# A change to a kernel

A Trainium2 kernel in raw Bass. Each change is traced through the code before it is run; then its result is given, and at the end why.

## The inputs

From the reference program:

~~~python
kernel_name = 'mk_gps_d1_gnn_r32_6d92fe'
~~~

The reference program's inputs, by name, type and shape:

~~~text
x: float32 [625, 1024]
src: int32 [10000]
dst: int32 [10000]
L0_gnn_W: float32 [4, 1024, 256]
L0_gnn_a_l: float32 [4, 256]
L0_gnn_a_r: float32 [4, 256]
L0_mix_w_qkv: float32 [1024, 3072]
L0_mix_w_o: float32 [1024, 1024]
L0_ffn_weight: float32 [1024, 1024]
L0_ffn_bias: float32 [1024]
~~~

## The kernel

This version passes the check below. Parts that the changes do not touch are left out, as marked.

~~~python
import concourse.bass as bass
from concourse import mybir
from contextlib import ExitStack
def gps_layer(nc, x, edges, a_lr, weights, ffn_weights, bias, out):
    f32, f32r, bf16 = mybir.dt.float32, mybir.dt.float32r, mybir.dt.bfloat16
    f16, i16, i32, fp8 = mybir.dt.float16, mybir.dt.int16, mybir.dt.int32, mybir.dt.float8e4
    ALU, ACT = mybir.AluOpType, mybir.ActivationFunctionType
    AX = mybir.AxisListType
    ds = bass.ds
    N, D = x.shape
    P = 125
    NT = N // P
    KT = D // 128
    HEADS, F = 4, 256
    CH = 512
    DK, PAIR = 64, 128
    NPAIR = D // PAIR
    HP = NPAIR // 2
    E = edges.shape[1]
    ET = E // P
    SEG = ET // NT
    RING = SEG // 2
    STATS_AT = [0, 1, 2, 3, 5, 6, 6, 7, 7]
    QUAD = 4
    HALF = (N + 1) // 2 + 1
    NPAD = 2 * ((N + 1) // 2)
    BASE = 4096
    GROUP_SEGS = [(0, 1), (2, 3), (4,)]
    NG = len(GROUP_SEGS)
    assert max(len(g) for g in GROUP_SEGS) * SEG * P < BASE and NT * P == N and ET * P == E
    MAGIC = 12582912.0
    NEG = -1.0e38
    NEG_FLOOR = -4.0e37
    SLOPE, LN_EPS, DEN_EPS = 0.2, 1e-5, 1e-6
    Z_CH, KV_CH, Q_CH = 2, 4, 2
    RQ = (Z_CH + KV_CH) * KT
    UPS = 2 * NT
    NU = D // CH * KT
    ctx = ExitStack()
    with ctx:
        base = (nc.sbuf_base + 31) // 32 * 32
        AREA = 60480
        RAW, WHI, WLO = 126016, 134208, 142400
        KVO, CNT, MSK, ELB, GAT = 150592, 154752, 161024, 167296, 172320
        PHI, TERN, TMP, FRAW, IOTA, END = 174752, 184992, 193184, 203424, 207520, 208800
        ctx.enter_context(nc.sbuf_tensor("arena", [128, END], mybir.dt.uint8))
        def at(name, shape, dtype, offset):
            return nc.alloc_sbuf_tensor_at(name, shape, dtype, offset=base + offset)
        def sb(name, shape, dtype=f32):
            return ctx.enter_context(nc.sbuf_tensor(name, shape, dtype))
# ... lines 51 to 53 left out
        z_hi = at("z_hi", [P, NT, D], f32r, AREA)
        z_lo = at("z_lo", [P, NT, D], f32r, AREA + 20480)
# ... lines 56 to 61 left out
        alr = at("alr", [P, 2, D], f32, AREA + 48512)
# ... lines 63 to 76 left out
        el_rows = at("el_rows", [P, 2, N], f32, ELB)
        q_t = at("q_t", [128, NPAIR, N], f32, CNT)
        packed = at("packed", [P, NG, NT, HALF], f32, GAT)
        score = at("score", [P, 2, N], f32, GAT)
        exp_a = at("exp_a", [P, N], f32, GAT + 5024)
        exp_b = at("exp_b", [P, N], f32, GAT + 7552)
        prob = at("prob", [P, 2, N], f32, GAT + 10080)
        pt_hi = at("pt_hi", [P, NT, P], f32r, GAT + 15104)
        pt_lo = at("pt_lo", [P, NT, P], f32r, GAT + 17632)
        diag = at("diag", [P, 2, NT, P], f32, GAT + 10080)
        junk = at("junk", [P, F], f32, GAT)
        centred = at("centred", [P, NT, D], f32, RAW)
        phi_q = at("phi_q", [P, NT, CH], f32, PHI)
        f_raw = at("f_raw", [128, 2, CH], f32, FRAW)
        above = at("above", [128, 2, CH], fp8, IOTA)
        bias_sb = at("bias_sb", [P, D], f32, PHI)
        quant_t = at("quant_t", [128, 2, KT, 128], bf16, PHI + 4096)
        tmp = at("tmp", [P, NT, CH], f32, TMP)
        unpack = at("unpack", [P, NT, HALF], f32, TMP)
        rows = at("rows", [P, 2, D], f32, TMP)
        iota = at("iota", [P, NPAD], f16, IOTA)
        ident = sb("ident", [128, 128])
        ones = sb("ones", [128, 128])
# ... lines 100 to 103 left out
        elr = sb("elr", [P, NT, 2 * HEADS])
        sm = sb("sm", [P, UPS, 6])
        ssum = sb("ssum", [P, UPS])
        rsum = sb("rsum", [P, UPS])
        den = sb("den", [P, 2, 2 * NPAIR])
        amax = sb("amax", [P, NT + 1])
        gmax = sb("gmax", [1, 1])
        abs_sum = sb("abs_sum", [128, NU + 1])
        scales = sb("scales", [128, 8])
        ps = ctx.enter_context(nc.psum_tensor("ps", [128, 8, 512], f32))
        pt_ps = ps[:, 5:7, :].rearrange("p b (c q) -> p (b c) q", q=128)
        AGG = 7
        def sem(name):
            return ctx.enter_context(nc.semaphore(name))
        edges_in, alr_in, bias_in = sem("edges_in"), sem("alr_in"), sem("bias_in")
        row_t_in = sem("row_t_in")
        x_in = [sem(f"x_in{t}") for t in range(NT)]
        raw_in = [sem(f"raw_in{s}") for s in range(QUAD)]
        f_in = [sem(f"f_in{s}") for s in range(2)]
        consts = sem("consts")
# ... lines 124 to 128 left out
        ln_a, ln_std = sem("ln_a"), sem("ln_std")
        row_mid, row_ready, row_t = sem("row_mid"), sem("row_ready"), sem("row_t")
        act_ready = sem("act_ready")
        up = sem("up")
        w_hi_ready, w_ready = sem("w_hi_ready"), sem("w_ready")
        w_used = sem("w_used")
        proj_done = sem("proj_done")
        z_hi_ready, z_used = sem("z_hi_ready"), sem("z_used")
        el = sem("el")
        el_ps, el_free = sem("el_ps"), sem("el_free")
        st = sem("st")
        exps = sem("exps")
        pr = sem("pr")
        pt_done, pt_hi_ready, pt_ready = sem("pt_done"), sem("pt_hi_ready"), sem("pt_ready")
        agg_done, agg_free = sem("agg_done"), sem("agg_free")
        rs = sem("rs")
        kq_copy, kq_min, kq_exp, kq_ready = sem("kq_copy"), sem("kq_min"), sem("kq_exp"), sem("kq_ready")
        ones_v, kv_done, kv_free = sem("ones_v"), sem("kv_done"), sem("kv_free")
        qt_done, qt_free = sem("qt_done"), sem("qt_free")
        f_abs, fscale, fs_ps = sem("f_abs"), sem("fscale"), sem("fs_ps")
        f_above, f_tern = sem("f_above"), sem("f_tern")
        num_done, at_v, attn_ready = sem("num_done"), sem("at_v"), sem("attn_ready")
        attn_t, attn_hi, attn_lo = sem("attn_t"), sem("attn_hi"), sem("attn_lo")
        wo_done, x1, centred_in = sem("wo_done"), sem("x1"), sem("centred_in")
        gm, gm_ps = sem("gm"), sem("gm_ps")
        quant, quant_ps, quant_ready = sem("quant"), sem("quant_ps"), sem("quant_ready")
        biased, ffn_done, y_ready, stored = sem("biased"), sem("ffn_done"), sem("y_ready"), sem("stored")
        X1S = 14
        LNS = 10
        ELS = 4
        EL0 = 1 + Z_CH * NT * ELS
        QT_STEP = 2 * KT - NT
        TERN_FIRST = 6
        NUNIT = HEADS * NT
        UNIT_STEPS = [5, 6, 7, 9, 10, 11, 12, 13, 14, 15]
        EL_STEP = 3
        def unit(u):
            return u // NT, u % NT
        def stream_q(i):
            return RQ + i if i < QUAD else RQ + QUAD + 2 * (i - QUAD) + 1
        def stream_o(i):
            return RQ + QUAD + 2 * i if i < NU - QUAD else RQ + NU + i
        NSTREAM = RQ + 2 * NU
        EARLY = RQ + QUAD
        block = ctx.enter_context(nc.Block())
        @block.sync
        def _(sp):
            sp.dma_start(edge_i[:], edges.rearrange("a (p t) -> p a t", p=P)).then_inc(edges_in, 16)
            for t in range(NT):
                sp.dma_start(x_sb[:, t, :], x[t * P:(t + 1) * P, :]).then_inc(x_in[t], 16)
            for s in range(QUAD):
                sp.dma_start(w_raw[:, s, :], weights[s]).then_inc(raw_in[s], 16)
            sp.dma_start(alr[:], bass.AP(a_lr.tensor, 0, [[0, P], [1, 2 * D]])).then_inc(alr_in, 16)
            def load_quad(q):
                for s in range(QUAD):
                    sp.wait_ge(w_ready, q * QUAD + (s + 1 - QUAD))
                    sp.dma_start(w_raw[:, s, :], weights[ds(q * QUAD + s, 1)].rearrange("a p n -> p (a n)"))\
                      .then_inc(raw_in[s], 16)
            for s in range(2):
                sp.dma_start(f_raw[:, s, :], ffn_weights[s]).then_inc(f_in[s], 16)
            with sp.Fori(1, NU // 2) as h:
                for s in range(2):
                    sp.wait_ge(f_abs, h * 2 + (s - 1))
                    sp.dma_start(f_raw[:, s, :], ffn_weights[ds(h * 2 + s, 1)].rearrange("a p n -> p (a n)"))\
                      .then_inc(f_in[s], 16)
            for s in range(2):
                sp.wait_ge(f_abs, NU + s - 1)
                sp.dma_start(f_raw[:, s, :], ffn_weights[s]).then_inc(f_in[s], 16)
            QA = EARLY // QUAD + 1
            with sp.Fori(1, QA) as q:
                load_quad(q)
            with sp.Fori(QA, NSTREAM // QUAD) as q:
                load_quad(q)
                for s in range(2):
                    u = (q - QA) * 2 + (s + 2)
                    sp.wait_ge(f_tern, u - 1)
                    sp.dma_start(f_raw[:, s, :], ffn_weights[ds(u, 1)].rearrange("a p n -> p (a n)"))\
                      .then_inc(f_in[s], 16)
            for u in range(2 + 2 * (NSTREAM // QUAD - QA), NU):
                sp.wait_ge(f_tern, u - 1)
                sp.dma_start(f_raw[:, u % 2, :], ffn_weights[u]).then_inc(f_in[u % 2], 16)
            sp.wait_ge(qt_done, 2 * NT)
            sp.dma_start(bias_sb[:], bass.AP(bias.tensor, 0, [[0, P], [1, D]])).then_inc(bias_in, 16)
            for t in range(NT):
                for c in range(2):
                    sp.wait_ge(y_ready, 2 * t + c + 1)
                    sp.dma_start(out[t * P:(t + 1) * P, c * CH:(c + 1) * CH],
                                 x_sb[:, t, c * CH:(c + 1) * CH]).then_inc(stored, 16)
            sp.wait_ge(stored, 16 * 2 * NT)
        @block.gpsimd
        def _(pool):
            pool.iota(iota[:], [[1, NPAD]], base=0, channel_multiplier=0,
                      allow_small_or_imprecise_dtypes=True).then_inc(consts, 1)
            pool.memset(zeros[:], 0.0).then_inc(consts, 1)
            pool.memset(ones[:], 1.0).then_inc(consts, 1)
            pool.memset(ident[:], 0.0).then_inc(consts, 1)
            pool.wait_ge(consts, 4)
            pool.affine_select(out=ident[:], in_=ident[:], compare_op=ALU.not_equal, fill=1.0, base=0,
                               pattern=[[-1, 128]], channel_multiplier=1).then_inc(consts, 1)
            pool.memset(kv_blocks[:], 0.0).then_inc(kv_zero, 1)
            def lo_quad(q):
                for s in range(QUAD):
                    pool.wait_ge(w_hi_ready, q * QUAD + (s + 1))
                    pool.tensor_tensor(w_lo[:, s, :], w_raw[:, s, :], w_hi[:, s, :].bitcast(f32),
                                       ALU.subtract).then_inc(w_ready, 1)
            lo_quad(0)
            for t in range(NT):
                for b in range(2):
                    pool.wait_ge(row_t_in, 2 * t + b + 1)
                    sl = (slice(None), slice(4 * b, 4 * b + 4), slice(t * P, (t + 1) * P))
                    pool.tensor_tensor(act_lo[sl], row_t_sb[:, b, :, :], act_hi[sl].bitcast(f32),
                                       ALU.subtract).then_inc(act_ready, 1)
            with pool.Fori(1, EARLY // QUAD) as q:
                lo_quad(q)
            def lo_q(i):
                pool.wait_ge(w_hi_ready, stream_q(i) + 1)
                pool.tensor_tensor(w_lo[:, i % QUAD, :], w_raw[:, stream_q(i) % QUAD, :],
                                   w_hi[:, i % QUAD, :].bitcast(f32), ALU.subtract).then_inc(w_ready, 1)
            def lo_o(i):
                c, k = i // KT, i % KT
                pool.wait_ge(w_hi_ready, stream_o(i) + 1)
                pool.tensor_tensor(wo_lo[:, k, c * CH:(c + 1) * CH], w_raw[:, stream_o(i) % QUAD, :],
                                   wo_hi[:, k, c * CH:(c + 1) * CH].bitcast(f32),
                                   ALU.subtract).then_inc(w_ready, 1)
# ... lines 253 to 261 left out
        def _(act):
            def hi_unit(slot):
                act.activation(w_hi[:, slot, :], w_raw[:, slot, :], ACT.Copy).then_inc(w_hi_ready, 1)
            def row(t):
                act.wait_ge(ln_a, LNS * t + 5)
                act.activation(ln[:, t, 1:2], ln[:, t, 0:1], ACT.Sqrt).then_inc(ln_std, 1)
                if t >= 2:
                    act.wait_ge(row_t, 2 * (t - 1))
                act.activation(rows[:, t % 2, :], x_sb[:, t, :], ACT.Identity, bias=ln[:, t, 7:8]).then_inc(row_mid, 1)
                act.wait_ge(row_mid, t + 1)
                act.wait_ge(ln_a, LNS * (t + 1))
                act.activation(rows[:, t % 2, :], rows[:, t % 2, :], ACT.Identity, scale=ln[:, t, 6:7])\
                   .then_inc(row_ready, 1)
            def split_rows(t):
                for b in range(2):
                    src = pt_ps[:, 4 * b:4 * b + 4, :P]
                    act.wait_ge(row_t, 2 * t + b + 1)
                    act.activation(act_hi[:, 4 * b:4 * b + 4, t * P:(t + 1) * P], src, ACT.Copy)
                    if t >= 1:
                        act.wait_ge(act_ready, 2 * (t - 1) + b + 1)
                    act.activation(row_t_sb[:, b, :, :], src, ACT.Copy).then_inc(row_t_in, 1)
            def copy_counts(g):
                for nt in range(NT):
                    act.wait_ge(count_done, g * NT + nt + 1)
                    act.activation(packed[:, g, nt, :], ps[:P, nt, :HALF], ACT.Copy).then_inc(bank_free, 1)
            def abs_of(pair):
                for u in (2 * pair, 2 * pair + 1):
                    act.wait_ge(f_in[u % 2], 16 * (u // 2 + 1))
                    act.activation(f_raw[:, u % 2, :], f_raw[:, u % 2, :], ACT.Abs,
                                   accum_out=abs_sum[:, u:u + 1]).then_inc(f_abs, 1)
            row(0)
            for s in range(QUAD):
# ... lines 294 to 307 left out
            copy_counts(2)
            def step_split(ci, k, q):
                s = k % QUAD
                act.wait_ge(raw_in[s], q * 16 + 16)
                if k < KT - 1:
                    act.wait_ge(w_used, ci * (KT - 1) + (k + 1))
                else:
                    act.wait_ge(proj_done, ci * NT + NT)
                hi_unit(s)
            with act.Fori(0, Z_CH) as c:
                for k in range(KT - 1):
                    step_split(c, k, c * 2 + (k // QUAD + 1))
                for nt in range(NT):
                    act.wait_ge(proj_done, c * NT + (nt + 1))
                    act.wait_ge(z_used, c * NT + (nt + 1))
                    act.activation(tmp[:, nt, :], ps[:P, nt, :], ACT.Copy).then_inc(bank_free, 1)
                step_split(c, KT - 1, c * 2 + 2)
                for nt in range(NT):
                    act.wait_ge(bank_free, (c + NG) * NT + (nt + 1))
                    act.activation(z_hi[:, nt, ds(c * CH, CH)], tmp[:, nt, :], ACT.Copy).then_inc(z_hi_ready, 1)
            def phi(dst, ci, round_, between=None):
                def exp(nt):
                    act.wait_ge(kq_min, round_ * NT + (nt + 1))
                    act.activation(dst[:, nt, :], dst[:, nt, :], ACT.Exp).then_inc(kq_exp, 1)
                for nt in range(NT):
                    act.wait_ge(proj_done, ci * NT + (nt + 1))
                    act.wait_ge(kq_ready, round_ * NT + (nt + 1))
                    act.activation(tmp[:, nt, :], ps[:P, nt, :], ACT.Copy).then_inc(bank_free, 1)
                    if nt >= 1:
                        exp(nt - 1)
                if between:
                    between()
                exp(NT - 1)
            def exps_of(u, un):
                b = u % 2
                act.wait_ge(st, un * 6 + 6)
                act.wait_ge(pr, un * 2 + 1)
                act.activation(exp_a[:], score[:, b, :], ACT.Exp, bias=sm[:, u, 2:3]).then_inc(exps, 1)
                act.activation(exp_b[:], score[:, b, :], ACT.Exp, bias=sm[:, u, 3:4], scale=SLOPE).then_inc(exps, 1)
            with act.Fori(0, 2) as j:
                for g in range(2 * KT):
                    if g == EL_STEP + 1:
                        for a in range(2):
                            act.wait_ge(el_ps, j * 2 + (a + 1))
                            act.activation(el_rows[:, a, :].rearrange("p (c q) -> p c q", q=P),
                                           pt_ps[:P, 0:NT, :P], ACT.Copy).then_inc(el_free, 1)
                        exps_of(0, j * UPS)
                    if g in UNIT_STEPS:
                        u = UNIT_STEPS.index(g)
                        act.wait_ge(pt_done, j * UPS + (u + 1))
                        act.wait_ge(agg_done, j * UPS + (u + 1))
                        act.activation(pt_hi[:], pt_ps[:P, 0:NT, :P], ACT.Copy).then_inc(pt_hi_ready, 1)
                        if u + 1 < UPS:
                            exps_of(u + 1, j * UPS + (u + 1))
                    def split():
                        ci = j * 2 + (Z_CH + g // KT)
                        step_split(ci, g % KT, ci * 2 + (g % KT // QUAD + 1))
                    if g == KT - 1:
                        phi(k_sb, j * 2 + Z_CH, j, split)
                    elif g == 2 * KT - 1:
                        for nt in range(NT):
                            act.wait_ge(proj_done, (j * 2 + (Z_CH + 1)) * NT + (nt + 1))
                            act.wait_ge(ones_v, 1)
                            act.wait_ge(kv_done, j * 2 + 1)
                            act.activation(v_sb[:, nt, :, 0:PAIR],
                                           ps[:P, nt, :].rearrange("p (r f) -> p r f", f=PAIR),
                                           ACT.Copy).then_inc(bank_free, 1)
                        split()
                    else:
                        split()
            def hi_at(dst, pos):
                act.wait_ge(raw_in[pos % QUAD], 16 * (pos // QUAD + 1))
                act.activation(dst, w_raw[:, pos % QUAD, :], ACT.Copy).then_inc(w_hi_ready, 1)
            def hi_q(i):
                ci, k = Z_CH + KV_CH + i // KT, i % KT
                if i + QUAD < NU:
                    if k < KT - 1:
                        act.wait_ge(w_used, ci * (KT - 1) + k + 1)
                    else:
                        act.wait_ge(proj_done, ci * NT + NT)
                    hi_at(w_hi[:, i % QUAD, :], stream_q(i + QUAD))
            def copy_q_t(i):
                c, t = i // NT, i % NT
                act.wait_ge(qt_done, i + 1)
                act.activation(q_t[:, HP * c:HP * c + HP, t * P:(t + 1) * P],
                               pt_ps[:, 4 * (i % 2):4 * (i % 2) + 4, :P], ACT.Copy).then_inc(qt_free, 1)
            act.wait_ge(agg_done, NUNIT + 1)
            act.wait_ge(kv_done, 2 * 2 + 1)
            for i in range(NU):
                ci = Z_CH + KV_CH + i // KT
                hi_at(wo_hi[:, i % KT, i // KT * CH:(i // KT + 1) * CH], stream_o(i))
                if i % KT == KT - 1:
                    phi(phi_q, ci, 2 + i // KT, lambda: hi_q(i))
                else:
                    hi_q(i)
                if i >= QT_STEP:
                    copy_q_t(i - QT_STEP)
            for i in range(NT, 2 * NT):
                copy_q_t(i)
            def second_ln(t):
                act.wait_ge(x1, X1S * t + 7)
                act.activation(centred[:, t, :], x_sb[:, t, :], ACT.Identity, bias=ln[:, t, 7:8]).then_inc(centred_in, 1)
                act.activation(ln[:, t, 1:2], ln[:, t, 0:1], ACT.Sqrt).then_inc(ln_std, 1)
            for t in range(NT):
                for b in range(2):
                    act.wait_ge(attn_t, 2 * t + b + 1)
                    act.activation(act_hi[:, 4 * b:4 * b + 4, t * P:(t + 1) * P],
                                   ps[:, 4 + b, :].rearrange("p (c q) -> p c q", q=128)[:, :, :P],
                                   ACT.Copy).then_inc(attn_hi, 1)
                if t >= 1:
                    second_ln(t - 1)
            second_ln(NT - 1)
            for t in range(NT):
                for b in range(2):
# ... lines 422 to 424 left out
                    act.activation(quant_t[:, t % 2, 4 * b:4 * b + 4, :P],
                                   ps[:, 6 + b, :].rearrange("p (c q) -> p c q", q=128)[:, :, :P],
                                   ACT.Copy, bias=-MAGIC).then_inc(quant_ready, 1)
        @block.vector
        def _(dve):
            def rstd_step(i, c, signal, n):
# ... lines 431 to 434 left out
                elif i == 1:
                    dve.tensor_tensor(c[:, 3:4], c[:, 2:3], c[:, 2:3], ALU.mult).then_inc(signal, 1)
                elif i == 2:
                    dve.tensor_tensor(c[:, 4:5], c[:, 3:4], c[:, 0:1], ALU.mult).then_inc(signal, 1)
                elif i == 3:
                    dve.tensor_scalar(c[:, 5:6], c[:, 4:5], -0.5, 1.5, ALU.mult, ALU.add).then_inc(signal, 1)
# ... lines 441 to 451 left out
            def onehots(n, s):
                dve.wait_ge(oh_used, n * SEG + (s + 1))
                dve.tensor_scalar(onehot_dst[:, s % RING, :], iota[:], dst_f[:, ds(n * SEG + s, 1)], None,
                                  ALU.is_equal).then_inc(oh_ready, 1)
                dve.tensor_scalar(onehot_src[:, s % RING, :], iota[:, :HALF], src_half[:, ds(n * SEG + s, 1)],
                                  src_worth[:, ds(n * SEG + s, 1)], ALU.is_equal, ALU.mult).then_inc(oh_ready, 1)
# ... lines 458 to 475 left out
            def segment(n, rows_at):
                for s in range(SEG):
                    steps = [(t, i) for t, first in rows_at for i, at_ in enumerate(STATS_AT) if first + at_ == s]
                    for t, step in steps:
                        if step == 2:
                            dve.wait_ge(ln_a, t * LNS + 2)
                    onehots(n, s)
                    for t, step in steps:
                        statistics(t, step)
# ... lines 485 to 487 left out
            segment(NT - 1, [])
            dve.wait_ge(f_abs, NU)
            dve.reduce_sum(abs_sum[:, NU:NU + 1], abs_sum[:, :NU], axis=AX.X).then_inc(fscale, 1)
            dve.wait_ge(row_t, 2 * NT)
            ups = 0
            dve.wait_ge(bank_free, NG * NT)
            for g in range(NG):
                pk, un, cs = packed[:, g, :, :], unpack[:], csum[:]
                dve.tensor_scalar(un, pk, -BASE / 2.0 + 48.0, 1.0 / BASE, ALU.add, ALU.mult).then_inc(up, 1)
                ups += 1
                dve.wait_ge(up, ups)
                dve.tensor_scalar(un, un, MAGIC, MAGIC, ALU.add, ALU.subtract).then_inc(up, 1)
                ups += 1
                dve.wait_ge(up, ups)
                dve.scalar_tensor_tensor(pk, un, -float(BASE), pk, ALU.mult, ALU.add).then_inc(up, 1)
                if g == 0:
                    dve.tensor_copy(cs, un).then_inc(up, 1)
# ... lines 505 to 516 left out
                              packed[:, NG - 1, :, :NPAD // 2], ALU.add).then_inc(up, 1)
            ups += 1
            dve.wait_ge(up, ups)
            dve.tensor_scalar(no_edge[:], counts[:], 0.0, NEG, ALU.is_equal, ALU.mult).then_inc(up, 1)
            ups += 1
            dve.wait_ge(up, ups)
            dve.sem_inc(z_used, NT)
            dve.wait_ge(alr_in, 16)
            dve.sem_inc(el, 1)
            with dve.Fori(0, Z_CH) as c:
                for nt in range(NT):
                    for a in range(2):
                        for side in range(2):
                            if a == 0 and side == 0:
                                dve.wait_ge(bank_free, (c + NG) * NT + (nt + 1))
                            dve.wait_ge(el, (c * NT + nt) * ELS + (2 * a + side + 1))
                            dve.scalar_tensor_tensor(
                                out=junk[:], in0=tmp[:, nt, a * F:(a + 1) * F], scalar=1.0,
                                in1=alr[:, side, ds(c * CH + a * F, F)], op0=ALU.mult, op1=ALU.mult,
                                accum_out=elr[:, nt, ds(c * 2 + (side * HEADS + a), 1)]).then_inc(el, 1)
                    dve.wait_ge(el, (c * NT + nt) * ELS + (ELS + 1))
                    dve.wait_ge(z_hi_ready, c * NT + (nt + 1))
                    dve.tensor_tensor(z_lo[:, nt, ds(c * CH, CH)], tmp[:, nt, :],
                                      z_hi[:, nt, ds(c * CH, CH)].bitcast(f32), ALU.subtract).then_inc(z_used, 1)
            dve.wait_ge(z_used, (1 + Z_CH) * NT)
            dve.wait_ge(fs_ps, 1)
            dve.tensor_scalar(scales[:, 0:1], ps[:, 7, 0:1], 1.0 / (D * D), None, ALU.mult).then_inc(fscale, 1)
            dve.wait_ge(fscale, 2)
            dve.tensor_scalar(scales[:, 1:2], scales[:, 0:1], 0.5, None, ALU.mult).then_inc(fscale, 1)
            dve.tensor_scalar(scales[:, 2:3], scales[:, 0:1], -0.5, None, ALU.mult).then_inc(fscale, 1)
            dve.wait_ge(fscale, 4)
            dve.sem_inc(kq_ready, NT)
            dve.memset(v_sb[:, :, :, PAIR:PAIR + 1], 1.0).then_inc(ones_v, 1)
            dve.sem_inc(pr, 1)
            def phi(dst, round_, ci):
                def end(nt):
                    dve.wait_ge(kq_exp, round_ * NT + (nt + 1))
                    dve.scalar_tensor_tensor(dst[:, nt, :], tmp[:, nt, :], 1.0, dst[:, nt, :],
                                             ALU.add, ALU.max).then_inc(kq_ready, 1)
                for nt in range(NT):
                    dve.wait_ge(bank_free, (ci + NG) * NT + (nt + 1))
                    dve.tensor_scalar(dst[:, nt, :], tmp[:, nt, :], 0.0, None, ALU.min).then_inc(kq_min, 1)
                    if nt >= 1:
                        end(nt - 1)
                end(NT - 1)
            def scores(u, j):
                a, dt = unit(u)
                un = j * UPS + u
                er = sm[:, u, 5:6]
                s0 = un * 6
                dve.tensor_scalar(er, elr[:, dt, ds(j * 2 + (HEADS + a), 1)], 0.0, None, ALU.add).then_inc(st, 1)
                dve.tensor_tensor_reduce(
                    out=score[:, u % 2, :], in0=no_edge[:, dt, :N],
                    in1=el_rows[:, a, :], scale=1.0, scalar=2 * NEG,
                    op0=ALU.add, op1=ALU.max, accum_out=sm[:, u, 0:1]).then_inc(st, 1)
                dve.wait_ge(st, s0 + 2)
                dve.tensor_scalar(sm[:, u, 1:2], sm[:, u, 0:1], er, NEG_FLOOR, ALU.add, ALU.max).then_inc(st, 1)
                dve.wait_ge(st, s0 + 3)
                dve.scalar_tensor_tensor(sm[:, u, 4:5], sm[:, u, 1:2], SLOPE, sm[:, u, 1:2],
                                         ALU.mult, ALU.max).then_inc(st, 1)
                dve.wait_ge(st, s0 + 4)
                dve.tensor_tensor(sm[:, u, 2:3], er, sm[:, u, 4:5], ALU.subtract).then_inc(st, 1)
                dve.scalar_tensor_tensor(sm[:, u, 3:4], er, SLOPE, sm[:, u, 4:5],
                                         ALU.mult, ALU.subtract).then_inc(st, 1)
            def probs(u, j):
                a, dt = unit(u)
                un = j * UPS + u
                dve.wait_ge(exps, un * 2 + 2)
                dve.tensor_tensor(exp_a[:], exp_a[:], exp_b[:], ALU.max).then_inc(pr, 1)
                dve.wait_ge(pr, un * 2 + 2)
                dve.tensor_tensor_reduce(out=prob[:, u % 2, :], in0=exp_a[:], in1=counts[:, dt, :N], scale=1.0,
                                         scalar=0.0, op0=ALU.mult, op1=ALU.add,
                                         accum_out=ssum[:, u:u + 1]).then_inc(pr, 1)
            def take(u, j):
                un = j * UPS + u
                dve.wait_ge(pt_hi_ready, un + 1)
                dve.tensor_tensor(pt_lo[:], pt_ps[:P, 0:NT, :P], pt_hi[:].bitcast(f32),
                                  ALU.subtract).then_inc(pt_ready, 1)
            def add_gat(u, j):
                a, dt = unit(u)
                un = j * UPS + u
                dve.tensor_scalar(rsum[:, u:u + 1], ssum[:, u:u + 1], 1e-30, None, ALU.max).then_inc(rs, 1)
                dve.wait_ge(rs, un * 2 + 1)
                dve.reciprocal(rsum[:, u:u + 1], rsum[:, u:u + 1]).then_inc(rs, 1)
                dve.wait_ge(rs, un * 2 + 2)
                dve.wait_ge(agg_done, un + 2)
                cols = ds(j * 2 * F + a * F, F)
                dve.scalar_tensor_tensor(x_sb[:, dt, cols], ps[:P, AGG, :F], rsum[:, u:u + 1],
                                         x_sb[:, dt, cols], ALU.mult, ALU.add).then_inc(agg_free, 1)
            with dve.Fori(0, 2) as j:
                for a in range(2):
                    for s in range(NT):
                        if a == 0 and s == 0:
                            dve.wait_ge(pr, j * (2 * UPS) + 1)
                        dve.tensor_scalar(diag[:, a, s, :], ident[:P, :P], elr[:, s, ds(j * 2 + a, 1)], None,
                                          ALU.mult).then_inc(el, 1)
                dve.wait_ge(up, ups)
                dve.wait_ge(el_free, j * 2 + 2)
                scores(0, j)
                probs(0, j)
                for u in range(UPS):
                    if UNIT_STEPS[u] == KT + 1:
                        phi(k_sb, j, j * 2 + Z_CH)
                    if u + 1 < UPS:
                        scores(u + 1, j)
                    take(u, j)
                    if u + 1 < UPS:
                        probs(u + 1, j)
                    add_gat(u, j)
                for b in range(2):
                    dve.wait_ge(kv_done, j * 2 + (b + 2))
                    dve.wait_ge(kv_zero, 1)
                    for h in range(2):
                        rws = slice(h * DK, (h + 1) * DK)
                        src = ps[rws, 5 + b, :2 * (PAIR + 1)].rearrange("p (r f) -> p r f", f=PAIR + 1)
                        dst = kv_blocks[rws, ds(j * HP + 2 * b, 2), :]
                        dve.tensor_copy(dst[:, :, h * DK:(h + 1) * DK], src[:, :, h * DK:(h + 1) * DK]).then_inc(kv_free, 1)
                        dve.tensor_copy(dst[:, :, PAIR + h:PAIR + h + 1], src[:, :, PAIR:PAIR + 1]).then_inc(kv_free, 1)
            def ternary(u):
                b, c, k = u % 2, u // KT, u % KT
                dve.wait_ge(f_in[b], 16 * ((NU + u) // 2 + 1))
                if u >= 2:
                    dve.wait_ge(f_tern, u - 1)
                dve.tensor_scalar(above[:, b, :], f_raw[:, b, :], scales[:, 1:2], None, ALU.is_gt,
                                  saturate=False).then_inc(f_above, 1)
                dve.wait_ge(f_above, u + 1)
                dve.scalar_tensor_tensor(tern[:, k, c * CH:(c + 1) * CH], f_raw[:, b, :], scales[:, 2:3],
                                         above[:, b, :], ALU.is_lt, ALU.subtract,
                                         saturate=False).then_inc(f_tern, 1)
            for u in range(TERN_FIRST):
                ternary(u)
# ... lines 648 to 651 left out
            PB = [3, 3, 2]
            def attention(t):
                for b, n in enumerate(PB):
                    dve.wait_ge(num_done, 3 * t + b + 1)
                    src = ps[:P, 5 + b, :n * (PAIR + 2)].rearrange("p (r f) -> p r f", f=PAIR + 2)
                    dve.tensor_scalar(den[:, t % 2, 6 * b:6 * b + 2 * n].rearrange("p (r h) -> p r h", h=2),
                                      src[:, :, PAIR:PAIR + 2], DEN_EPS, None, ALU.add).then_inc(at_v, 1)
                dve.wait_ge(at_v, 4 * t + 3)
                dve.reciprocal(den[:, t % 2, :], den[:, t % 2, :]).then_inc(at_v, 1)
# ... lines 661 to 670 left out
            def attn_split(t):
                for b in range(2):
                    dve.wait_ge(attn_hi, 2 * t + b + 1)
                    sl = (slice(None), slice(4 * b, 4 * b + 4), slice(t * P, (t + 1) * P))
                    dve.tensor_tensor(act_lo[sl], ps[:, 4 + b, :].rearrange("p (c q) -> p c q", q=128)[:, :, :P],
                                      act_hi[sl].bitcast(f32), ALU.subtract).then_inc(attn_lo, 1)
# ... lines 677 to 719 left out
            def quantise(t):
                dve.tensor_scalar(rows[:, t % 2, :], centred[:, t, :], ln[:, t, 5:6], 127.0,
                                  ALU.mult, ALU.min).then_inc(quant, 1)
                dve.wait_ge(quant, 3 + 2 * t + 1)
                dve.tensor_scalar(rows[:, t % 2, :], rows[:, t % 2, :], -128.0, MAGIC, ALU.max, ALU.add).then_inc(quant, 1)
            def finish(t):
                dve.wait_ge(biased, t + 1)
                for c in range(2):
                    dve.wait_ge(ffn_done, 2 * t + c + 1)
                    dve.scalar_tensor_tensor(x_sb[:, t, c * CH:(c + 1) * CH], ps[:P, 2 * (t % 2) + c, :],
                                             scales[:P, 5:6], x_sb[:, t, c * CH:(c + 1) * CH],
                                             ALU.mult, ALU.add).then_inc(y_ready, 1)
# ... lines 732 to 739 left out
        def _(pe):
            def three_pass(dst, a, b, first, last):
                pe.matmul(dst, a[0], b[0], start=first, stop=False)
                pe.matmul(dst, a[0], b[1], start=False, stop=False)
                return pe.matmul(dst, a[1], b[0], start=False, stop=last)
            def row_transposes(n):
                pe.wait_ge(row_ready, n + 1)
                for b in range(2):
                    if n > 0:
                        pe.wait_ge(row_t_in, 2 * (n - 1) + b + 1)
                    for c in range(4):
                        last = pe.transpose(pt_ps[:, 4 * b + c, :P],
                                            rows[:, n % 2, (4 * b + c) * 128:(4 * b + c + 1) * 128], ident[:P, :P])
                    last.then_inc(row_t, 1)
            def count(half, end):
                with pe.Fori(half, end) as q:
                    for s in range(RING):
                        pe.wait_ge(oh_ready, q * (2 * RING) + (2 * s + 2))
                        for nt in range(NT):
                            last = pe.matmul(ps[:P, nt, :HALF], onehot_dst[:, s, nt * P:(nt + 1) * P],
                                             onehot_src[:, s, :], start=False, stop=False)
                        last.then_inc(oh_used, 1)
            pe.sem_inc(oh_used, RING)
            pe.wait_ge(consts, 5)
            for g, segs in enumerate(GROUP_SEGS):
# ... lines 765 to 768 left out
                for n in segs:
# ... lines 770 to 777 left out
                    if n == segs[-1]:
                        for nt in range(NT):
                            pe.matmul(ps[:P, nt, :HALF], zeros[:], iota[:, :HALF], start=False,
                                      stop=True).then_inc(count_done, 1)
            pe.wait_ge(act_ready, 2 * NT)
            def step(ci, k, unit_no, slot):
                pe.wait_ge(w_ready, unit_no)
                for nt in range(NT):
                    if k == 0:
                        pe.wait_ge(bank_free, (ci + NG - 1) * NT + (nt + 1))
                    rws = slice(nt * P, (nt + 1) * P)
                    last = three_pass(ps[:P, nt, :], (act_hi[:, k, rws], act_lo[:, k, rws]),
                                      (w_hi[:, slot, :], w_lo[:, slot, :]), k == 0, k == KT - 1)
                    if k == KT - 1:
                        last.then_inc(proj_done, 1)
                if k < KT - 1:
                    last.then_inc(w_used, 1)
            with pe.Fori(0, Z_CH) as c:
                for k in range(KT):
                    step(c, k, c * KT + (k + 1), k % QUAD)
            pe.wait_ge(fscale, 1)
            pe.matmul(ps[:, 7, 0:1], ones[:], abs_sum[:, NU:NU + 1], start=True, stop=True).then_inc(fs_ps, 1)
            pe.sem_inc(kv_done, 1)
            pe.sem_inc(agg_done, 1)
            pe.sem_inc(agg_free, 1)
            pe.sem_inc(kv_free, 1)
            with pe.Fori(0, 2) as j:
                for g in range(2 * KT):
                    u = UNIT_STEPS.index(g) if g in UNIT_STEPS else None
                    if u is not None:
                        a, dt = unit(u)
                        un = j * UPS + u
                        pe.wait_ge(pr, un * 2 + 3)
                        for s in range(NT):
                            last = pe.transpose(pt_ps[:P, s, :P], prob[:, u % 2, s * P:(s + 1) * P], ident[:P, :P])
                        last.then_inc(pt_done, 1)
                    ci = j * 2 + (Z_CH + g // KT)
                    step(ci, g % KT, ci * KT + (g % KT + 1), g % QUAD)
                    if g == EL_STEP:
                        for a in range(2):
                            pe.wait_ge(el, j * (2 * NT) + (EL0 + a * NT + NT))
                            if a == 1:
                                pe.wait_ge(el_free, j * 2 + 1)
                            else:
                                pe.wait_ge(kv_free, j * 8 + 1)
                            for s in range(NT):
                                last = pe.matmul(pt_ps[:P, s, :P], ones[:P, :P], diag[:, a, s, :], start=True, stop=True)
                            last.then_inc(el_ps, 1)
                    if u is not None:
                        pe.wait_ge(pt_ready, un + 1)
                        pe.wait_ge(agg_free, un + 1)
                        cols = ds(j * 2 * F + a * F, F)
                        for s in range(NT):
                            last = three_pass(ps[:P, AGG, :F], (pt_hi[:, s, :], pt_lo[:, s, :]),
                                              (z_hi[:, s, cols], z_lo[:, s, cols]), s == 0, s == NT - 1)
                        last.then_inc(agg_done, 1)
                pe.wait_ge(bank_free, (j * 2 + (Z_CH + 1 + NG)) * NT + NT)
                pe.wait_ge(kq_ready, j * NT + 2 * NT)
                for b in range(2):
                    for r in range(2):
                        pr_ = 2 * b + r
                        for nt in range(NT):
                            last = pe.matmul(ps[:, 5 + b, r * (PAIR + 1):(r + 1) * (PAIR + 1)],
                                             k_sb[:, nt, pr_ * PAIR:(pr_ + 1) * PAIR], v_sb[:, nt, pr_, :],
                                             start=nt == 0, stop=nt == NT - 1)
                    last.then_inc(kv_done, 1)
            def q_transposes(i):
                pe.wait_ge(kq_ready, 3 * NT + i + 1)
                if i >= 2:
                    pe.wait_ge(qt_free, i - 1)
                for r in range(HP):
                    last = pe.transpose(pt_ps[:, 4 * (i % 2) + r, :P], phi_q[:, i % NT, r * 128:(r + 1) * 128],
                                        ident[:P, :P])
                last.then_inc(qt_done, 1)
            for i in range(NU):
                if i == QT_STEP:
                    pe.wait_ge(kv_free, 2 * 8 + 1)
                if i >= QT_STEP:
                    q_transposes(i - QT_STEP)
# ... lines 857 to 859 left out
            def numerator(t):
                for r in range(NPAIR):
                    b, i = r // 3, r % 3
                    last = pe.matmul(ps[:P, 5 + b, i * (PAIR + 2):(i + 1) * (PAIR + 2)],
                                     q_t[:, r, t * P:(t + 1) * P], kv_blocks[:, r, :], start=True, stop=True)
                    if i == 2 or r == NPAIR - 1:
                        last.then_inc(num_done, 1)
            def attn_transposes(t):
                for b in range(2):
                    pe.wait_ge(attn_ready, 6 * (t + 1))
                    for c in range(4):
                        last = pe.transpose(ps[:, 4 + b, c * 128:c * 128 + P],
                                            rows[:, t % 2, (4 * b + c) * 128:(4 * b + c + 1) * 128], ident[:P, :P])
                    last.then_inc(attn_t, 1)
# ... lines 874 to 898 left out
            def quant_transposes(t):
                pe.wait_ge(quant, 3 + 2 * (t + 1))
                for b in range(2):
                    if t > 0:
                        pe.wait_ge(quant_ready, 2 * (t - 1) + b + 1)
                    for c in range(4):
                        last = pe.transpose(ps[:, 6 + b, c * 128:c * 128 + P],
                                            rows[:, t % 2, (4 * b + c) * 128:(4 * b + c + 1) * 128], ident[:P, :P])
                    last.then_inc(quant_ps, 1)
# ... lines 908 to 920 left out
def _units(w):
    rows, cols = w.shape
    return w.reshape(rows // 128, 128, cols // 512, 512).transpose(2, 0, 1, 3).reshape(-1, 128, 512)
# ... lines 924 to 943 left out
def kernel(x, src, dst, L0_gnn_W, L0_gnn_a_l, L0_gnn_a_r, L0_mix_w_qkv, L0_mix_w_o, L0_ffn_weight, L0_ffn_bias):
# ... lines 945 to 953 left out
    args = [nc.dram_tensor(k, v.shape, mybir.dt.from_np(v.dtype), kind="ExternalInput").ap()
            for k, v in arrays.items()]
    out = nc.dram_tensor("out_0", x.shape, mybir.dt.float32, kind="ExternalOutput").ap()
# ... lines 957 to 960 left out
~~~

## The check

Each version is built for the chip and then run in the instruction-level simulator with its race detector on. The run must end, and the outputs must be finite and agree with the reference within bounds. A version can fail by a data race, a semaphore race, a deadlock, NaN or inf, wrong values, a read of memory that it has not written, or a refusal by the build. The simulator fills memory that was never written with NaN and refuses most reads of bytes that still belong to an earlier tile.

## Change 1, to the kernel above

~~~diff
--- before.py
+++ after.py
@@ -83,7 +83,7 @@
         prob = at("prob", [P, 2, N], f32, GAT + 10080)
         pt_hi = at("pt_hi", [P, NT, P], f32r, GAT + 15104)
         pt_lo = at("pt_lo", [P, NT, P], f32r, GAT + 17632)
-        diag = at("diag", [P, 2, NT, P], f32, GAT + 10080)
+        diag = at("diag", [P, 2, NT, P], f32, FRAW)
         junk = at("junk", [P, F], f32, GAT)
         centred = at("centred", [P, NT, D], f32, RAW)
         phi_q = at("phi_q", [P, NT, CH], f32, PHI)
@@ -111,7 +111,7 @@
         abs_sum = sb("abs_sum", [128, NU + 1])
         scales = sb("scales", [128, 8])
         ps = ctx.enter_context(nc.psum_tensor("ps", [128, 8, 512], f32))
-        pt_ps = ps[:, 5:7, :].rearrange("p b (c q) -> p (b c) q", q=128)
+        pt_ps = ps[:, 5:8, :].rearrange("p b (c q) -> p (b c) q", q=128)
         AGG = 7
         def sem(name):
             return ctx.enter_context(nc.semaphore(name))
@@ -135,6 +135,7 @@
         proj_done = sem("proj_done")
         z_hi_ready, z_used = sem("z_hi_ready"), sem("z_used")
         el = sem("el")
+        diag_ready = sem("diag_ready")
         el_ps, el_free = sem("el_ps"), sem("el_free")
         st = sem("st")
         exps = sem("exps")
@@ -156,12 +157,11 @@
         X1S = 14
         LNS = 10
         ELS = 4
-        EL0 = 1 + Z_CH * NT * ELS
         QT_STEP = 2 * KT - NT
         TERN_FIRST = 6
         NUNIT = HEADS * NT
         UNIT_STEPS = [5, 6, 7, 9, 10, 11, 12, 13, 14, 15]
-        EL_STEP = 3
+        EL_STEP = 2
         def unit(u):
             return u // NT, u % NT
         def stream_q(i):
@@ -191,12 +191,12 @@
                     sp.wait_ge(f_abs, h * 2 + (s - 1))
                     sp.dma_start(f_raw[:, s, :], ffn_weights[ds(h * 2 + s, 1)].rearrange("a p n -> p (a n)"))\
                       .then_inc(f_in[s], 16)
-            for s in range(2):
-                sp.wait_ge(f_abs, NU + s - 1)
-                sp.dma_start(f_raw[:, s, :], ffn_weights[s]).then_inc(f_in[s], 16)
             QA = EARLY // QUAD + 1
             with sp.Fori(1, QA) as q:
                 load_quad(q)
+            for s in range(2):
+                sp.wait_ge(el_ps, 2 * 2)
+                sp.dma_start(f_raw[:, s, :], ffn_weights[s]).then_inc(f_in[s], 16)
             with sp.Fori(QA, NSTREAM // QUAD) as q:
                 load_quad(q)
                 for s in range(2):
@@ -325,7 +325,7 @@
                 for nt in range(NT):
                     act.wait_ge(bank_free, (c + NG) * NT + (nt + 1))
                     act.activation(z_hi[:, nt, ds(c * CH, CH)], tmp[:, nt, :], ACT.Copy).then_inc(z_hi_ready, 1)
-            def phi(dst, ci, round_, between=None):
+            def phi(dst, ci, round_, between, interleaved=False):
                 def exp(nt):
                     act.wait_ge(kq_min, round_ * NT + (nt + 1))
                     act.activation(dst[:, nt, :], dst[:, nt, :], ACT.Exp).then_inc(kq_exp, 1)
@@ -333,11 +333,11 @@
                     act.wait_ge(proj_done, ci * NT + (nt + 1))
                     act.wait_ge(kq_ready, round_ * NT + (nt + 1))
                     act.activation(tmp[:, nt, :], ps[:P, nt, :], ACT.Copy).then_inc(bank_free, 1)
-                    if nt >= 1:
+                    if nt >= 1 and interleaved:
                         exp(nt - 1)
-                if between:
-                    between()
-                exp(NT - 1)
+                between()
+                for nt in range(NT - 1 if interleaved else 0, NT):
+                    exp(nt)
             def exps_of(u, un):
                 b = u % 2
                 act.wait_ge(st, un * 6 + 6)
@@ -350,7 +350,7 @@
                         for a in range(2):
                             act.wait_ge(el_ps, j * 2 + (a + 1))
                             act.activation(el_rows[:, a, :].rearrange("p (c q) -> p c q", q=P),
-                                           pt_ps[:P, 0:NT, :P], ACT.Copy).then_inc(el_free, 1)
+                                           pt_ps[:P, a * NT:(a + 1) * NT, :P], ACT.Copy).then_inc(el_free, 1)
                         exps_of(0, j * UPS)
                     if g in UNIT_STEPS:
                         u = UNIT_STEPS.index(g)
@@ -397,7 +397,7 @@
                 ci = Z_CH + KV_CH + i // KT
                 hi_at(wo_hi[:, i % KT, i // KT * CH:(i // KT + 1) * CH], stream_o(i))
                 if i % KT == KT - 1:
-                    phi(phi_q, ci, 2 + i // KT, lambda: hi_q(i))
+                    phi(phi_q, ci, 2 + i // KT, lambda: hi_q(i), i == NU - 1)
                 else:
                     hi_q(i)
                 if i >= QT_STEP:
@@ -523,28 +523,40 @@
             dve.sem_inc(z_used, NT)
             dve.wait_ge(alr_in, 16)
             dve.sem_inc(el, 1)
-            with dve.Fori(0, Z_CH) as c:
+            def take_z(c):
                 for nt in range(NT):
                     for a in range(2):
                         for side in range(2):
                             if a == 0 and side == 0:
                                 dve.wait_ge(bank_free, (c + NG) * NT + (nt + 1))
                             dve.wait_ge(el, (c * NT + nt) * ELS + (2 * a + side + 1))
+                            col = side * HEADS + 2 * c + a
                             dve.scalar_tensor_tensor(
                                 out=junk[:], in0=tmp[:, nt, a * F:(a + 1) * F], scalar=1.0,
-                                in1=alr[:, side, ds(c * CH + a * F, F)], op0=ALU.mult, op1=ALU.mult,
-                                accum_out=elr[:, nt, ds(c * 2 + (side * HEADS + a), 1)]).then_inc(el, 1)
+                                in1=alr[:, side, c * CH + a * F:c * CH + (a + 1) * F], op0=ALU.mult, op1=ALU.mult,
+                                accum_out=elr[:, nt, col:col + 1]).then_inc(el, 1)
                     dve.wait_ge(el, (c * NT + nt) * ELS + (ELS + 1))
                     dve.wait_ge(z_hi_ready, c * NT + (nt + 1))
-                    dve.tensor_tensor(z_lo[:, nt, ds(c * CH, CH)], tmp[:, nt, :],
-                                      z_hi[:, nt, ds(c * CH, CH)].bitcast(f32), ALU.subtract).then_inc(z_used, 1)
-            dve.wait_ge(z_used, (1 + Z_CH) * NT)
+                    dve.tensor_tensor(z_lo[:, nt, c * CH:(c + 1) * CH], tmp[:, nt, :],
+                                      z_hi[:, nt, c * CH:(c + 1) * CH].bitcast(f32), ALU.subtract).then_inc(z_used, 1)
+            def diagonals(j):
+                for a in range(2):
+                    if j > 0:
+                        dve.wait_ge(el_ps, a + 1)
+                    for s in range(NT):
+                        dve.tensor_scalar(diag[:, a, s, :], ident[:P, :P], elr[:, s, 2 * j + a:2 * j + a + 1], None,
+                                          ALU.mult).then_inc(diag_ready, 1)
+            take_z(0)
             dve.wait_ge(fs_ps, 1)
             dve.tensor_scalar(scales[:, 0:1], ps[:, 7, 0:1], 1.0 / (D * D), None, ALU.mult).then_inc(fscale, 1)
+            diagonals(0)
             dve.wait_ge(fscale, 2)
             dve.tensor_scalar(scales[:, 1:2], scales[:, 0:1], 0.5, None, ALU.mult).then_inc(fscale, 1)
             dve.tensor_scalar(scales[:, 2:3], scales[:, 0:1], -0.5, None, ALU.mult).then_inc(fscale, 1)
             dve.wait_ge(fscale, 4)
+            take_z(1)
+            dve.wait_ge(z_used, (1 + Z_CH) * NT)
+            diagonals(1)
             dve.sem_inc(kq_ready, NT)
             dve.memset(v_sb[:, :, :, PAIR:PAIR + 1], 1.0).then_inc(ones_v, 1)
             dve.sem_inc(pr, 1)
@@ -604,22 +616,17 @@
                 dve.scalar_tensor_tensor(x_sb[:, dt, cols], ps[:P, AGG, :F], rsum[:, u:u + 1],
                                          x_sb[:, dt, cols], ALU.mult, ALU.add).then_inc(agg_free, 1)
             with dve.Fori(0, 2) as j:
-                for a in range(2):
-                    for s in range(NT):
-                        if a == 0 and s == 0:
-                            dve.wait_ge(pr, j * (2 * UPS) + 1)
-                        dve.tensor_scalar(diag[:, a, s, :], ident[:P, :P], elr[:, s, ds(j * 2 + a, 1)], None,
-                                          ALU.mult).then_inc(el, 1)
                 dve.wait_ge(up, ups)
                 dve.wait_ge(el_free, j * 2 + 2)
                 scores(0, j)
+                scores(1, j)
                 probs(0, j)
                 for u in range(UPS):
                     if UNIT_STEPS[u] == KT + 1:
                         phi(k_sb, j, j * 2 + Z_CH)
-                    if u + 1 < UPS:
-                        scores(u + 1, j)
                     take(u, j)
+                    if u + 2 < UPS:
+                        scores(u + 2, j)
                     if u + 1 < UPS:
                         probs(u + 1, j)
                     add_gat(u, j)
@@ -792,11 +799,11 @@
                         last.then_inc(proj_done, 1)
                 if k < KT - 1:
                     last.then_inc(w_used, 1)
+            pe.wait_ge(fscale, 1)
+            pe.matmul(ps[:, 7, 0:1], ones[:], abs_sum[:, NU:NU + 1], start=True, stop=True).then_inc(fs_ps, 1)
             with pe.Fori(0, Z_CH) as c:
                 for k in range(KT):
                     step(c, k, c * KT + (k + 1), k % QUAD)
-            pe.wait_ge(fscale, 1)
-            pe.matmul(ps[:, 7, 0:1], ones[:], abs_sum[:, NU:NU + 1], start=True, stop=True).then_inc(fs_ps, 1)
             pe.sem_inc(kv_done, 1)
             pe.sem_inc(agg_done, 1)
             pe.sem_inc(agg_free, 1)
@@ -815,13 +822,15 @@
                     step(ci, g % KT, ci * KT + (g % KT + 1), g % QUAD)
                     if g == EL_STEP:
                         for a in range(2):
-                            pe.wait_ge(el, j * (2 * NT) + (EL0 + a * NT + NT))
-                            if a == 1:
-                                pe.wait_ge(el_free, j * 2 + 1)
+                            pe.wait_ge(diag_ready, j * (2 * NT) + (a * NT + NT))
+                            if a == 0:
+                                pe.wait_ge(kv_free, j * 8 + 1)
                             else:
-                                pe.wait_ge(kv_free, j * 8 + 1)
+                                pe.wait_ge(agg_free, j * UPS + 1)
+                                pe.wait_ge(fscale, 2)
                             for s in range(NT):
-                                last = pe.matmul(pt_ps[:P, s, :P], ones[:P, :P], diag[:, a, s, :], start=True, stop=True)
+                                last = pe.matmul(pt_ps[:P, a * NT + s, :P], ones[:P, :P], diag[:, a, s, :],
+                                                 start=True, stop=True)
                             last.then_inc(el_ps, 1)
                     if u is not None:
                         pe.wait_ge(pt_ready, un + 1)
~~~

### Trace

1. The hunks, in order.
 - `diag` moves from `GAT + 10080` to `FRAW`.
 - `pt_ps` grows from banks 5-6 to banks 5-7, so 12 chunks of 128 columns.
 - Semaphore `diag_ready` is new; `EL0` goes; `EL_STEP` becomes 2.
 - SP: the first two `f_raw` reloads move behind quads 1 to 13 and wait for `el_ps` 4.
 - ACT `phi`: exps come after all copies unless `interleaved`. The `el_rows` copy reads chunks `a * NT` to `a * NT + 4`.
 - DVE: the z loop becomes `take_z(c)`; `diagonals(0)` and `diagonals(1)` run before the j loop; `scores` runs one unit further ahead.
 - PE: the `fs_ps` matmul moves before the z loop. The a=1 broadcast no longer waits for `el_free`, but for `agg_free` and `fscale` 2, and writes chunks 5-9.

2. Bytes of `diag`. Size 2·5·125·4 = 5000, so 203424 to 208424. It covers `f_raw` (203424-207520), most of `iota` (207520-208772) and part of `above` (to 208544). END is 208800, so it fits. Could a DVE write in `diagonals(0)` hit a live reader?
 - `iota` is read by DVE onehots, earlier on DVE, and by the PE matmuls on `zeros[:], iota[:, :HALF]`. Those signal `count_done`, ACT then signals `bank_free`, and DVE passed `dve.wait_ge(bank_free, NG * NT)`.
 - `f_raw` is read and rewritten by the ACT Abs; `dve.wait_ge(f_abs, NU)` orders all 16.

 Both are ordered.

3. The other end of that lifetime. SP's reload waits `sp.wait_ge(el_ps, 2 * 2)`. `el_ps` is raised once per (j, a), by the last of five matmuls, and the Trainium skill's tensor-engine page states that matmuls complete in program order, so 4 means that every `diag` read is over. `above` is first written in `ternary(0)`, behind `f_in` 16·((16+0)//2+1) = 144, which is the reload itself (8 loads gave 128). Ordered.

4. Can SP stall on `el_ps` 4? QA = 52//4+1 = 14, so quads 1-13 (units to 55) are issued first. The j=1, g=2 broadcast follows PE unit 4·8+3 = 35. Units up to 55 need `w_ready` up to 52, which Pool's early quads supply without any later SP load. `f_tern` is first needed at q=14, after the reloads. No cycle.

5. `diag` values. `take_z(0)` writes `elr` columns 0, 1, 4, 5. Its last `el` wait, at nt=4, is 4·4+5 = 21, after all 20 increments and the initial one, so `diagonals(0)` reads finished columns 0 and 1. `take_z(1)` writes 2 and 3; `diagonals(1)` follows its `el` wait 41. `diagonals(1)` overwrites half a after `el_ps` a+1, which is PE's j=0 read of that half. `diag_ready` stands at 5, 10, 15, 20; PE waits 5, 10 at j=0 and 15, 20 at j=1. All agree.

6. Could DVE's wait for `el_ps` before the j loop deadlock? PE must reach j=0, g=2. Its step for ci=2 needs `bank_free` from the ACT copies of c=1, which need `z_used` up to 10: 5 from `sem_inc` and 5 from `take_z(0)`. Broadcast a=1 needs `fscale` 2, incremented before `diagonals(0)`. `kv_free` 1 and `agg_free` 1 come from PE itself. The moved `fs_ps` matmul waits `fscale` 1, which DVE gives before any z work. No cycle is seen in the printed lines; the exact ACT order in lines 294-307 is not shown.

7. ACT `phi`. At round 0, copies wait `kq_ready` 1 to 5, all given by `sem_inc(kq_ready, NT)`; none needs an exp of its own round. DVE does min(0), min(1), then waits for exp(0), which ACT gives after copies 0-4 and `between`. `between` waits `raw_in` and `proj_done` only. For `phi_q` at i=7, `hi_q(7)` needs position 67 (quad 16); SP reaches it after `f_tern` 4, and six ternaries precede the `phi` calls as far as printed. It ends.

8. Score look-ahead. `scores(u + 2)` rewrites `score[u % 2]`, last read by `exps_of(u)`; `probs(u)` already waited `exps` 2·un+2 in an earlier trip. `sm` is indexed by u. `st` stays at six per unit, in order: for un=0 it ends at 6, for un=1 at 12, matching `un * 6 + 6`. At j=1, `scores(1)` overwrites slot 1, whose unit-9 exps were awaited by `probs(9)`. Closed. The dropped wait `j * (2 * UPS) + 1` protected only the old `prob`/`diag` overlap.

9. Banks of the broadcast. Chunk i lies in bank 5 + i//4. Half a=0 takes chunks 0-4: bank 5 whole, and bank 6 columns 0-124. Half a=1 takes chunks 5-9: bank 6 chunks 5, 6, 7 and bank 7 chunks 8, 9. The two halves share bank 6, on the same 125 partitions. Does anything hold PE's a=1 writes until ACT has read half 0?

 PE after a=0: `last.then_inc(el_ps, 1)`, then `pe.wait_ge(diag_ready, j * (2 * NT) + (a * NT + NT))` for 10, `pe.wait_ge(agg_free, j * UPS + 1)` for 1, `pe.wait_ge(fscale, 2)`. At j=0 these can all be met already, and none comes from ACT. The removed `pe.wait_ge(el_free, j * 2 + 1)` was the one that did.

 ACT at g=3: `act.wait_ge(el_ps, j * 2 + (a + 1))` for 1, then it reads `pt_ps[:P, a * NT:(a + 1) * NT, :P]` with a=0, columns of banks 5 and 6. Its preceding `step_split` at g=2 waits `w_used` of PE's step g=2, which precedes the broadcast on PE. So ACT can start on `el_ps` 1, just when PE starts chunk 5 in bank 6.

10. Is that only a byte-disjoint neighbour? Chunk 4 and chunks 5-7 are disjoint bytes, so the values are not overwritten. But the Trainium skill's PSUM page says that a TensorE write and a ScalarE read in one bank and 32-partition quadrant collide even at disjoint columns, and asks for a semaphore guard by bank. No semaphore orders this pair. At j=1 the waits (`diag_ready` 20, `agg_free` 11, `fscale` 2) do not involve ACT's read either.

11. The other bank uses. Bank 7 column 0 of `fs_ps` is read by DVE before `fscale` 2, which the a=1 broadcast awaits. At j=1, `kv_free` 9 covers the kv reads in banks 5 and 6, and `agg_free` 11 the last aggregate in bank 7. Unit 0's transposes wait `pr` 3, which follows `el_free` 2 through `scores`, so both `el_rows` reads are over. `el_rows` at j=1 is rewritten only after `kv_free` 9, past all j=0 scores. The passing code hands the kv banks over one at a time, with `last.then_inc(kv_done, 1)` per b, so bank 6 here stands out.

12. Weighing: lifetimes of `diag`, semaphore counts and queue order close. What remains is bank 6, written by PE for a=1 while ACT copies half 0, with no wait between them. The forecast is a PSUM bank conflict reported as a data race at the first `el_rows` copy. If only byte overlap were reported, the version would be expected to pass.

Verdict before the run: it fails with a data race (chance of passing: 32 in 100).

### Result

The version failed with a data race.

~~~text
PsumBankConflict: PSUM bank conflict (core 0): Activation READ(ps) and the earlier PE WRITE(ps) both use PSUM bank 6, partitions 0-31, and nothing orders them: the earlier instruction is PE instruction #764 and engine Activation is only synchronized with PE instructions through #761.
Prior Instruction I-3726 :  PE Matmult out=[dt.float32@ps_set+3456:[[4096, 125], [1, 125]]] in=[dt.float32@diag_84_set+875:[[1250, 125], [1, 125]], dt.float32@ones_set:[[128, 125], [1, 125]]] start_tensor_calc=True stop_tensor_calc=True tile_size=(128, 128) tile_position=(0, 0) 
Current Instruction I-733 : ACT Activation wait:S[el_ps]>=R[Activation_tmp_730] out=[dt.float32@el_rows_75_set:[[1250, 125], [1, 625]]] in=[dt.float32@ps_set+2560:[[4096, 125], [128, 5], [1, 125]], 0, 1, 0] func=ActivationFunctionType.Copy  update:S[el_free]++1
~~~

## Trying a fix

Step 9 found it. PE's write at offset 3456 is chunk 7 of `pt_ps` in bank 6, a=1 with s=2; `el_ps` 1 reaches only #761, chunk 4, before #764. The a=1 branch needs `el_free` back: three banks cannot hold two five-chunk halves without sharing one.

~~~diff
--- before.py
+++ after.py
@@ -827,4 +827,5 @@
                                 pe.wait_ge(kv_free, j * 8 + 1)
                             else:
+                                pe.wait_ge(el_free, j * 2 + 1)
                                 pe.wait_ge(agg_free, j * UPS + 1)
                                 pe.wait_ge(fscale, 2)
~~~

`el_free` 1 at j=0 and 3 at j=1 come from ACT's copy of half 0, so chunks 5-7 enter bank 6 only after that read. ACT reaches the copy through splits g=0 to 2, whose `w_used` counts PE has already given, so `diagonals(1)` still gets `el_ps` 2 and no cycle forms. The separate halves, early diagonals and score look-ahead stay. The remaining risk is a second fault that the first stop hid, perhaps in left-out lines; a pass is likely. Chance of passing: 84 in 100.

The patched version passed the check.

The run confirms that the `el_free` wait closes the bank 6 conflict, and that the first stop hid no second fault that the check reports; the patched version was not run on a chip. It cures the fault. It gives up the overlap of the a=1 broadcast with ACT's copy of half 0, and holds chunks 8 and 9 too, though bank 7 needs no such wait. PE could issue those two first and wait only before chunks 5-7.

## Why change 1 failed

The deciding rule is on the Trainium skill's PSUM page: two engines must not use one bank and 32-partition quadrant at once. Before the change both halves used chunks 0-4, and `pe.wait_ge(el_free, j * 2 + 1)` held PE back.

A chip could return wrong values where the two accesses overlap in time: the same page measured TensorE writes against ScalarE reads in one bank and quadrant raising `PSUM_COLLISION`, with mostly wrong reads.

The trace in hindsight. Step 9 decided it, and step 10 applied the bank and quadrant rule to disjoint columns. The result settles the doubt in step 12 over whether the checker reports only overlapping bytes: it reports the bank. Step 6 left lines before `copy_counts(2)` unseen, and step 7 counted ternaries "as far as printed"; the patched version, which keeps those parts, ran to the end.

To carry over. When a PSUM result is split into two regions so that a wait can be dropped, map each region's chunks to banks: if both touch one bank and quadrant, the reader of the first must still be ordered with the writer of the second.
